# A change to a kernel

A Trainium2 kernel in raw Bass. Each change is traced through the code before it is run; then its result is given, and at the end why.

## The inputs

From the reference program:

~~~python
kernel_name = 'mk_gnn_ffn_d1_gnn_r32_fc9f8d'
~~~

The reference program's inputs, by name, type and shape:

~~~text
x: float32 [3125, 256]
src: int32 [53125]
dst: int32 [53125]
edge_attr3_3x1: float32 [53125, 3, 1]
edge_attr3_5x1: float32 [53125, 5, 1]
edge_attr_64: float32 [53125, 64]
edge_weight1: float32 [53125, 1]
L0_gnn_W_down: float32 [256, 64]
L0_gnn_b_down: float32 [64]
L0_gnn_W_up0: float32 [64, 128]
L0_gnn_b_up0: float32 [128]
L0_gnn_W_up1: float32 [64, 128]
L0_gnn_W_uph: float32 [64, 128]
L0_gnn_W_n1: float32 [384, 256]
L0_gnn_b_n1: float32 [256]
L0_gnn_ln_g: float32 [256]
L0_gnn_ln_b: float32 [256]
L0_gnn_W_n2: float32 [256, 256]
L0_gnn_b_n2: float32 [256]
L0_ffn_W1: float32 [256, 1024]
L0_ffn_b1: float32 [1024]
L0_ffn_Wg: float32 [1024, 8]
L0_ffn_bg: float32 [8]
L0_ffn_Wd: float32 [8, 1024, 256]
L0_ffn_bd: float32 [8, 256]
~~~

## The kernel

This version passes the check below. Parts that the changes do not touch are left out, as marked.

~~~python
import concourse.bass as bass
from concourse import mybir
from contextlib import ExitStack
F32 = mybir.dt.float32
BF16 = mybir.dt.bfloat16
I32 = mybir.dt.int32
ALU = mybir.AluOpType
ACT = mybir.ActivationFunctionType
AX = mybir.AxisListType
N, D, P, E = 3125, 256, 64, 53125
HID, NE = 1024, 8
S3, S5 = 3, 5
PLANES = 1 + S3 + S5
LN_EPS = 1e-5
L = 128
NT = -(-N // L)
# ... lines 17 to 23 stand in the diff
SLOTS = 3
CAP = SLOTS * L
STEP = 8
# ... lines 27 to 29 left out
TILES = CHUNKS * CHUNK
NSUB = TILES // STEP
E_PAD = TILES * L
REC = P + PLANES + 1
R_FAC, R_LOC = P, P + PLANES
ROWS = NB * CAP
BASE_MAX = (NT - 1) * L
MREC = 2 * D + 2
MSLOTS = (N - NE) // L + NE
MSURE = NT // 4 * 4
TAG = 4096
# ... lines 41 to 47 stand in the diff
XBATCH = -(-NT // STEP)
DEPTH = 8
def gnn_moe(nc, x, src, dst, dst_row, dst_at, sph_b, sph_a, rbf, fac, w_down, b_down, w_up0, b_up0, w_up1, w_uph,
            w_n1, b_n1, ln_g, ln_b, w_n2, b_n2, w1, b1, wg, bg, wd, bd, out):
    ctx = ExitStack()
    with ctx:
        def sb(name, shape, dt=F32):
            return ctx.enter_context(nc.sbuf_tensor(name, shape, dt))
        def sem(name):
            return ctx.enter_context(nc.semaphore(name))
        table = nc.dram_tensor("pair_table", [NT * L, P], F32, kind="Internal").ap()
        table3 = nc.dram_tensor("pair_table_parts", [NT * L, 3 * P], BF16, kind="Internal").ap()
        srt = nc.dram_tensor("sorted_edges", [ROWS, REC], F32, kind="Internal").ap()
# ... lines 61 to 64 left out
        arena = sb("arena", [L, 20920])
        work = sb("work", [L, WORK])
        at = 0
# ... lines 68 to 78 left out
        tab3 = early(3 * NT * P // 2).bitcast(BF16).rearrange("p (t j c) -> p t j c", j=3, c=P)
        rest = early(STEP * P).rearrange("p (t c) -> p t c", c=P)
        xn = [early(D).rearrange("p (k d) -> p k d", k=2) for _ in range(2)]
        dstw, ovr, capf = early(TILES), early(TILES), early(TILES)
        dup = dstw
        pairf, val, inv, posb = (early(TILES) for _ in range(4))
        shr = early(TILES).bitcast(I32)
        xst = early(NT * 6).rearrange("p (t s) -> p t s", s=6)
        zcols = ROWS * REC // L // ZREPS
# ... lines 88 to 95 stand in the diff
            at += 2 * SLOTS * REC
        oh6 = []
        for n in range(2):
            oh6.append(arena[:, at:at + 2 * SLOTS * W].rearrange("p (s w) -> p s w", w=W))
            at += 2 * SLOTS * W
        assert at <= 20920
        wd_sb = arena[:, 0:NE * HID // L * D]
        bd_sb = arena[:, NE * HID // L * D:(NE * HID // L + NE) * D]
        at = 0
        def take(n):
            nonlocal at
            at += n
            return work[:, at - n:at]
# ... lines 109 to 113 left out
        keyf = take(TILES)
# ... lines 115 to 118 left out
        prod = take(CHUNK * NKP).rearrange("p (t k) -> p t k", k=NKP)
        nbase, basef = take(NSUB), take(NSUB)
        basei = take(NSUB).bitcast(I32)
        posf = take(TILES)
        posi, cnt_i, cnt_s, rank_i = ([take(CHUNK).bitcast(I32) for _ in range(2)] for _ in range(4))
        rsum = [take(CHUNK) for _ in range(2)]
        assert at <= WORK
        none = sb("none", [1, NK])
        at = 0
# ... lines 128 to 134 stand in the diff
        ht = [take(D).rearrange("p (k n) -> p k n", k=2) for _ in range(2)]
        hx = [take(D).rearrange("p (k n) -> p k n", k=2) for _ in range(2)]
        hh = take(HID).rearrange("p (j n) -> p j n", j=HID // L)
        at_ohs = at
        assert at_ohs >= at_rec
        ohs = [take(2 * SLOTS * BW).rearrange("p (s k w) -> p s k w", k=PLANES, w=W) for _ in range(2)]
        lg = take(NT * NE).rearrange("p (t e) -> p t e", e=NE)
        assert at <= WORK
        at = at_ohs
# ... lines 144 to 146 left out
        at = 0
        le = take(NT * NE).rearrange("p (t e) -> p t e", e=NE)
        ohx, cum, sel = (take((NE + 1) * NT).rearrange("p (e t) -> p e t", t=NT) for _ in range(3))
        zer = take((NE + 1) * NT)
        kcm = take(MSLOTS * NE).rearrange("p (k e) -> p k e", e=NE)
        tix, eix, pad, mpos = (take(NT) for _ in range(4))
        cnt, slf, csl, off = (take(NE + 1) for _ in range(4))
        kex = take(MSLOTS)
        cni, kei, kused, mpi = (take(n).bitcast(I32) for n in (NE + 1, MSLOTS, MSLOTS, NT))
# ... lines 156 to 162 stand in the diff
            return arena[:, at - n:at]
        sp_rbf, sp_x, sp_pair = tail(P), tail(P), tail(P)
        sp_fac = tail(PLANES)
        sp_oh = tail(W)
# ... lines 167 to 173 stand in the diff
        lowb = sb("lowb", [L, L], BF16)
        uppb = sb("uppb", [L, L], BF16)
        keys = sb("keys", [L, NK], BF16)
        keysf = sb("keysf", [L, NB])
        iota_w = sb("iota_w", [L, W])
        wdn = sb("wdn", [L, 2, P])
        bdn_bc = sb("bdn_bc", [L, P])
        bdn_col = sb("bdn_col", [L, 1])
        wup = sb("wup", [L, 3, L])
        bup = sb("bup", [L, 1])
# ... lines 184 to 203 left out
        sp_eq = [sb(f"sp_eq{n}", [L, 1]) for n in range(2)]
# ... lines 205 to 208 left out
        nmr = sb("nmr", [L, NT])
        m1 = sb("m1", [L, NT])
        tok = sb("tok", [L, NT])
# ... lines 212 to 223 stand in the diff
            sp_ld sp_ix sp_gx sp_v sp_in sp_ps sp_add agg_zero sp_a sp_b""".split()
        s = {n: sem(n) for n in names}
        ld_x = [sem(f"ld_x{n}") for n in range(XGRP + 1)]
# ... lines 227 to 230 left out
        ld_ring = [sem(f"ld_ring{n}") for n in range(RING)]
# ... lines 232 to 251 left out
        def stages(bucket, stage, loop):
            def step(n_, i, half):
                for q in range(4):
                    if n_ is None or 4 * n_ + q < PAIRS:
                        bucket(i, 4 * half + q)
                    for lag, run, over in stage[q]:
                        if n_ is None or 0 <= n_ - lag < NT + over:
                            run(2 * i + half - lag, (half - lag) % 2)
            for n_ in range(DEPTH // 2 * 2 + 2):
                step(n_, n_ // 2, n_ % 2)
            with loop(DEPTH // 2 + 1, (NT - 1) // 2) as i:
                step(None, i, 0)
                step(None, i, 1)
            for n_ in range((NT - 1) // 2 * 2, NT + DEPTH):
                step(n_, n_ // 2, n_ % 2)
# ... lines 267 to 284 left out
        def _(sp):
            sp.dma_start(srci[:, :], src).then_inc(s["ld_idx"], 16)
            sp.dma_start(dsti[:, :], dst).then_inc(s["ld_idx"], 16)
            sp.dma_start(basei[:, :], dst_at.broadcast_to([L, NSUB])).then_inc(s["ld_idx"], 16)
            for g in range(XGRP):
                t0, t1 = g * XGRP, min((g + 1) * XGRP, NT - 1)
                sp.dma_start(res[:, t0:t1, :], x[t0 * L:t1 * L, :].rearrange("(t p) d -> p t d", p=L)).then_inc(ld_x[g], 16)
            sp.wait_ge(s["msets"], 1)
            sp.dma_start(res[0:N_TAIL, NT - 1, :], x[N_FULL:N, :]).then_inc(ld_x[XGRP], 16)
            sp.dma_start(facs, fac).then_inc(s["ld_edge"], 16)
            sp.dma_start(sph3, sph_a).then_inc(s["ld_edge"], 16)
            sp.dma_start(sph5, sph_b).then_inc(s["ld_edge"], 16)
            def load_rows(i, par):
                c = 2 * i + par
                if not (isinstance(i, int) and i == 0):
                    sp.wait_ge(s["gx_read"], 2 * c - 2)
                sp.dma_start(rb[par].rearrange("p h t c -> p h (t c)"),
                             rbf.rearrange("(h p t) c -> p h (t c)", p=L, t=STEP)[:, bass.ds(2 * c, 2), :]).then_inc(ld_rb[par], 16)
            def load_near(i, n):
                h = 4 * i + n
                if not (isinstance(i, int) and i == 0):
                    sp.wait_ge(s["abs_v"], h - 3)
                sp.dma_start(near[n], dst_row[bass.ds(h, 1), :].broadcast_to([L, SUB])).then_inc(ld_near[n], 16)
            def load_window(i, n):
                h = 4 * i + n
                lo = sp.value_load(basei[0:1, bass.ds(h, 1)], min_val=0, max_val=BASE_MAX)
                if not (isinstance(i, int) and i == 0):
                    sp.wait_ge(s["gx_ps"], h - 3)
                sp.dma_start(xwin[n], table3[bass.ds(lo, L), :].rearrange("p (j c) -> p j c", j=3)).then_inc(ld_xw[n], 16)
# ... lines 314 to 317 left out
            sp.wait_ge(s["base_set"], 1)
            sp.wait_ge(s["tbl3_out"], 16)
            for n in range(4):
                load_window(0, n)
            with sp.Fori(1, CHUNKS // 2) as i:
                for par in range(2):
                    load_near(i, 2 * par)
                    load_near(i, 2 * par + 1)
                    load_window(i, 2 * par)
                    load_window(i, 2 * par + 1)
# ... lines 328 to 339 stand in the diff
                        sp.wait_ge(s["sp_v"], 2 * (h * STEP + t))
                    sp.dma_start(sp_rbf, rbf.rearrange("(h p t) c -> p h t c", p=L, t=STEP)[:, bass.ds(h, 1), t, :]
                                 .rearrange("p h c -> p (h c)")).then_inc(s["sp_ld"], 16)
                for t in range(STEP):
                    spill_rows(0, t)
                with sp.Fori(1, NSUB) as h:
                    for t in range(STEP):
                        spill_rows(h, t)
            choose(sp, lambda: buckets(sp, load_bucket), general)
            sp.wait_ge(s["nx_ready"], NT)
            sp.dma_start(bd_sb, bd.rearrange("(a e) d -> a (e d)", a=1).broadcast_to([L, NE * D])).then_inc(s["ld_late"], 16)
# ... lines 351 to 353 left out
            sp.wait_ge(s["tok_out"], 16 * NT)
            def load_tile(i, j):
                sp.wait_ge(s["my_sb"], i * 4 + j + 1)
                sp.dma_start(mr[j][:, :], msrt[bass.ds((i * 4 + j) * L, L), :]).then_inc(ld_mr[j], 16)
# ... lines 358 to 360 left out
            sp.wait_ge(s["moe_rdy"], 1)
# ... lines 362 to 365 left out
        def _(gp):
            gp.iota(keysf[:, :], pattern=[[1, NB]], base=0, channel_multiplier=0, allow_small_or_imprecise_dtypes=True).then_inc(s["consts"], 1)
            gp.iota(iota_w[:, :], pattern=[[1, W]], base=0, channel_multiplier=0, allow_small_or_imprecise_dtypes=True).then_inc(s["consts"], 1)
# ... lines 369 to 393 left out
            def spill_gather(c):
                wait_apart(gp, s["sp_ix"], c + 1)
                gp.indirect_dma_start(out=sp_x, out_offset=None, in_=table[:, :],
                                      in_offset=bass.IndirectOffsetOnAxis(ap=sp_idx[:, 0:1], axis=0)).then_inc(s["sp_gx"], 16)
            def roots(n):
                with gp.Fori(0, n) as i:
                    wait_apart(gp, s["ln_m"], 2 * i + 2)
                    gp.tensor_scalar(v2[:, :], mv2[:, :, 1], LN_EPS, None, ALU.add).then_inc(s["ln_e"], 1)
                    wait_apart(gp, s["ln_e"], i + 1)
                    gp.tensor_tensor(r2[:, :], v2[:, :], minus_half[:, :], ALU.pow).then_inc(s["ln_r"], 1)
# ... lines 404 to 431 left out
        def _(act):
# ... lines 433 to 439 left out
            for h in range(2):
                for k, m in enumerate((w_up0, w_up1, w_uph)):
                    loads.append((wup[h * P:(h + 1) * P, k, :], m))
            for o, a in early_loads:
                act.dma_start(o, a).then_inc(s["ld_w0"], 16)
            act.wait_ge(s["zeros_set"], 1)
            for g in range(XGRP + 1):
# ... lines 447 to 453 stand in the diff
                act.wait_ge(s["xn_read"], t + 1)
                act.activation(xnt[:, t, :, :], ps[1 + t % 2][:, 0:D].rearrange("p (k n) -> p k n", k=2), ACT.Copy).then_inc(s["xt_sb"], 1)
# ... lines 456 to 458 left out
            def picks(i, n):
                h = 4 * i + n
                act.wait_ge(ld_near[n], 16 * i + 16)
                if not (isinstance(i, int) and i == 0 and n < 2):
                    act.wait_ge(s["pick_v"], h - 1)
                act.activation(away[n % 2], near[n], ACT.Abs, bias=nbase[:, bass.ds(h, 1)]).then_inc(s["abs_v"], 1)
# ... lines 465 to 467 left out
                act.activation(pick[n].rearrange("p t e -> p (t e)"), away[n % 2], ACT.Relu, bias=1.0, scale=-1.0).then_inc(s["pick_v"], 1)
            def turned_xt(g):
                t0, t1 = g * STEP, min((g + 1) * STEP, NT)
                act.wait_ge(s["pt_ps"], g + 1)
                act.activation(xT[:, 4 * t0:4 * t1, :], ps[3 + g % 2][:, 0:(t1 - t0) * 4 * W].rearrange("p (q w) -> p q w", w=W),
                               ACT.Identity, bias=bdn_col[:, :]).then_inc(s["pt_sb"], 1)
# ... lines 474 to 494 left out
            with act.Fori(1, CHUNKS // 2) as i:
# ... lines 496 to 500 left out
            def take_sums(i, j):
                if j % 2 == 0:
                    return
# ... lines 504 to 519 stand in the diff
                act.activation(hs[par], u[par], ACT.Silu).then_inc(s["sil_out"], 1)
            def turned_h(t, par):
                act.wait_ge(s["th_ps"], t + 1 + 2)
                act.activation(ht[par], ps[5][:, 0:D].rearrange("p (k n) -> p k n", k=2), ACT.Copy).then_inc(s["th_sb"], 1)
            def turned_x(t, par):
                act.wait_ge(s["tx_ps"], t + 1 + 2)
                act.activation(hx[par], ps[5][:, 0:D].rearrange("p (k n) -> p k n", k=2), ACT.Copy).then_inc(s["tx_sb"], 1)
            def gathered(t, par):
                act.wait_ge(s["g4_ps"], t + 1 + 1)
                act.activation(g4[:, :], ps[5][:, D:D + L], ACT.Copy).then_inc(s["g4_sb"], 1)
            def gelus(bank, out_, lo):
                for m in range(HALF):
                    done = act.activation(out_[:, lo + m, :], ps[bank][:, m * L:(m + 1) * L], ACT.Gelu, bias=b1c[:, lo + m:lo + m + 1])
                return done
            def gelu(h):
                def run(t, par):
                    act.wait_ge(s["h_ps"], 2 * t + h + 1)
                    act.wait_ge(s["g4_ps"], t + 1)
# ... lines 538 to 549 stand in the diff
                          zeros_m[:, :].unsqueeze(1).broadcast_to([L, 2 * (MSLOTS + 1), MREC // 2])).then_inc(s["zfill_m"], 16)
            choose(act, fused, general)
            act.wait_ge(s["ex_in"], 1)
# ... lines 553 to 556 left out
            def gelu_m(t, par):
                act.wait_ge(s["mh_ps"], t + 1)
                act.wait_ge(s["my_ps"], t + 1)
# ... lines 560 to 566 left out
            where = last_tiles(act)
            for k in range(MSURE - 2, MSLOTS):
                where(k, lambda: gelu_m(k, k % 2))
# ... lines 570 to 576 stand in the diff
                for k in range(2):
                    done = nc.tensor.transpose(ps[par][:, k * L:(k + 1) * L], src_[:, k * L:(k + 1) * L], ident[:, :])
                return done
# ... lines 580 to 600 left out
            def proj_t(g):
                t0, t1 = g * STEP, min((g + 1) * STEP, NT)
                if g >= 2:
                    pe.wait_ge(s["pt_sb"], g - 1)
# ... lines 605 to 611 stand in the diff
            pe.wait_ge(s["base_ready"], 1)
            nc.tensor.matmul(rank, onesf[0:1, :], none[:, :], start=True, stop=True)
            def count(m, par, k):
# ... lines 615 to 654 left out
            def sums(i, j):
                o, b = j % 2, i * RING + j
                pe.wait_ge(ld_ring[j], 16 * i + 16)
                pe.wait_ge(s["ohs_ready"], b + 1 + 2)
                if j % 2 == 0:
                    pe.wait_ge(s["agg_sb"], i * (RING // 2) + j // 2 + 1)
                for c in range(SLOTS):
                    for h in range(2):
                        done = nc.tensor.matmul(ps[0][h * P:(h + 1) * P, o * BW:(o + 1) * BW], ring[j][:, h, c, 0:P],
# ... lines 664 to 693 stand in the diff
                    done = nc.tensor.matmul(ps[4][:, 0:D], ht[par][:, k, :], wn2[:, k, :], start=(k == 0), stop=(k == 1))
                done.then_inc(s["y_ps"], 1)
            def hidden(out_, a, lo):
                for m in range(HALF):
                    for k in range(2):
                        done = nc.tensor.matmul(out_[:, m * L:(m + 1) * L], w1_sb[:, k, (lo + m) * L:(lo + m + 1) * L],
                                                a[:, k, :], start=(k == 0), stop=(k == 1))
                return done
            def turn_x(t, par, alone=0):
                pe.wait_ge(s["xf_ready"], t + 1)
                pe.wait_ge(s["th_sb"], (min(t + 2, NT) if isinstance(t, int) else t + 2 - alone) + 1)
                if not alone and not (isinstance(t, int) and t < 2):
                    pe.wait_ge(s["g4_sb"], t)
                turn(xf[par], 5).then_inc(s["tx_ps"], 1)
            def lift(h):
                def run(t, par):
                    pe.wait_ge(s["tx_sb"], t + 1 + 2)
                    pe.wait_ge(s["h_sb"], 2 * t + h + 1)
                    hidden(ps[6 + h], hx[par], h * HALF).then_inc(s["h_ps"], 1)
                return run
# ... lines 714 to 720 stand in the diff
                    done = nc.tensor.matmul(ps[5][g:g + L // 4, D:D + L], wgs[:, m, :], hh[:, m, :], start=(m < 4), stop=(m >= 4))
                done.then_inc(s["g4_ps"], 1)
            def logits(t, par, alone=0):
                pe.wait_ge(s["g4_sb"], t + 1 + 1)
                pe.wait_ge(s["y_read"], (min(t + 3, NT) if isinstance(t, int) else t + 3 - 2 * alone) + 1)
# ... lines 726 to 733 stand in the diff
                for h in range(2):
                    done = nc.tensor.matmul(ps[0][h * P:(h + 1) * P, 0:BW], sp_pair, sp_ohs[h].rearrange("p k w -> p (k w)"), start=True, stop=True)
                done.then_inc(s["sp_ps"], 1)
            def general():
                pe.wait_ge(s["pt_sb"], XBATCH)
                with pe.Fori(0, TILES) as c:
# ... lines 740 to 748 stand in the diff
                    lift(0)(t, par)
                    lift(1)(t, par)
                    gate(t, par, alone=1)
                    logits(t, par, alone=1)
# ... lines 753 to 771 left out
            def expert(i, j):
# ... lines 773 to 779 left out
                done.then_inc(s["my_ps"], 1)
# ... lines 781 to 795 left out
        def _(dve):
# ... lines 797 to 814 left out
            dve.tensor_scalar(uppb[:, :], lowf[:, :], -1.0, 1.0, ALU.mult, ALU.add).then_inc(s["base_ready"], 1)
# ... lines 816 to 820 left out
            dve.tensor_scalar(dsti, srci, W - 1, None, ALU.bitwise_and).then_inc(v, 1)
# ... lines 822 to 824 left out
            dve.tensor_scalar(srci, srci, W.bit_length() - 1, None, ALU.logical_shift_right).then_inc(v, 1)
            dve.wait_ge(v, own())
            dve.tensor_copy(locf, dsti)
            dve.tensor_copy(keyf, srci).then_inc(v, 1)
# ... lines 829 to 835 left out
            dve.tensor_scalar(inv, shr, 1.0 / HIGH - 1.0, 1.0, ALU.mult, ALU.add).then_inc(v, 1)
# ... lines 837 to 841 left out
            for d in range(1, STEP):
                dve.tensor_tensor(rows3[2][:, :, d:], rows3[0][:, :, d:], rows3[0][:, :, 0:STEP - d], ALU.is_equal).then_inc(v, 1)
                dve.wait_ge(v, own())
                dve.tensor_tensor(rows3[1][:, :, d:], rows3[1][:, :, d:], rows3[2][:, :, d:], ALU.add).then_inc(v, 1)
                dve.wait_ge(v, own())
            dve.wait_ge(s["msets"], 2)
            def guess(y, v_, var, sm, base):
                dve.tensor_scalar(v_, var, LN_EPS, None, ALU.add).then_inc(sm, 1)
# ... lines 850 to 852 left out
                dve.tensor_scalar(y.bitcast(I32), y.bitcast(I32), -1.0, RSQRT, ALU.mult, ALU.add).then_inc(sm, 1)
                dve.wait_ge(sm, base + 3)
            def rsqrt(y, v_, a, var, sm, base):
                guess(y, v_, var, sm, base)
                for n_ in range(3):
# ... lines 858 to 861 left out
                    dve.scalar_tensor_tensor(y, a, 1.5, y, ALU.add, ALU.mult).then_inc(sm, 1)
# ... lines 863 to 878 left out
            def take_tab(g):
                t0, t1 = g * STEP, min((g + 1) * STEP, NT)
                dve.wait_ge(s["pr_ps"], t1)
                dve.tensor_tensor(tab[:, t0:t1, :], ps[3 + g % 2][:, 0:(t1 - t0) * P].rearrange("p (t c) -> p t c", c=P),
                                  bdn_bc[:, :].unsqueeze(1).broadcast_to([L, t1 - t0, P]), ALU.add).then_inc(s["tab_v"], 1)
                dve.wait_ge(s["tab_v"], 4 * g + 1)
                dve.tensor_copy(tab3[:, t0:t1, 0, :], tab[:, t0:t1, :]).then_inc(s["tab_v"], 1)
                dve.wait_ge(s["tab_v"], 4 * g + 2)
                dve.tensor_tensor(rest[:, 0:t1 - t0, :], tab[:, t0:t1, :], tab3[:, t0:t1, 0, :], ALU.subtract).then_inc(s["tab_v"], 1)
                dve.wait_ge(s["tab_v"], 4 * g + 3)
                dve.tensor_copy(tab3[:, t0:t1, 1, :], rest[:, 0:t1 - t0, :]).then_inc(s["tab_v"], 1)
                dve.wait_ge(s["tab_v"], 4 * g + 4)
                dve.tensor_tensor(tab3[:, t0:t1, 2, :], rest[:, 0:t1 - t0, :], tab3[:, t0:t1, 1, :], ALU.subtract).then_inc(s["tab_sb"], 1)
# ... lines 892 to 924 left out
            def edge_rows(i, par):
# ... lines 926 to 941 left out
                dve.tensor_tensor(posf[:, cols], rank_i[par], posb[:, cols], ALU.add).then_inc(s["rank_v"], 1)
# ... lines 943 to 945 left out
                dve.scalar_tensor_tensor(posi[par], ovr[:, cols], float(1 << 20), posf[:, cols], ALU.mult, ALU.add).then_inc(s["pos_ready"], 1)
# ... lines 947 to 953 left out
            def add_x(t):
                row = res[:, bass.ds(t, 1), :].rearrange("p a d -> p (a d)")
                dve.tensor_scalar(row, row, r1[:, bass.ds(t, 1)], nmr[:, bass.ds(t, 1)], ALU.mult, ALU.add).then_inc(s["x_up"], 1)
# ... lines 957 to 983 left out
            dve.tensor_reduce(flaw[:, 2:3], dstw, AX.X, ALU.min).then_inc(v, 1)
# ... lines 985 to 988 left out
            dve.tensor_reduce(mxo[:, :], flaw[:, 0:3], AX.X, ALU.max).then_inc(s["sum_in"], 1)
            dve.wait_ge(s["ld_w"], 16 * 17)
            dve.wait_ge(s["x_up"], NT)
            dve.tensor_tensor(res[:, :, :], res[:, :, :], bn2[:, :].unsqueeze(1).broadcast_to([L, NT, D]), ALU.add)
            dve.wait_ge(s["sum_ps"], 1)
# ... lines 994 to 1000 stand in the diff
                dve.wait_ge(ld_ring[j], 16 * i + 16)
                slots = ring[j].rearrange("p m s r -> p (m s) r")
                dve.tensor_tensor(oh6[o], slots[:, :, R_LOC:R_LOC + 1].broadcast_to([L, 2 * SLOTS, W]),
                                  iota_w[:, :].unsqueeze(1).broadcast_to([L, 2 * SLOTS, W]), ALU.is_equal).then_inc(s["oh_w"], 1)
                dve.wait_ge(s["oh_w"], b + 1)
                dve.wait_ge(s["agg_ps"], b + 1 + RING - 2)
                dve.tensor_tensor(ohs[o], oh6[o].unsqueeze(2).broadcast_to([L, 2 * SLOTS, PLANES, W]),
                                  slots[:, :, R_FAC:R_FAC + PLANES].unsqueeze(3).broadcast_to([L, 2 * SLOTS, PLANES, W]),
                                  ALU.mult).then_inc(s["ohs_ready"], 1)
            def next_hot(i, j):
                if not isinstance(i, int) or i * RING + j + 1 < PAIRS:
                    hot(i + (j + 1) // RING, (j + 1) % RING)
            def pairx(t, par, general=False):
# ... lines 1014 to 1029 stand in the diff
                    t, par = h
                    dve.wait_ge(s["n1_ps"], t + 1 + 2)
                    dve.wait_ge(s["sil_out"], t + 1)
                    dve.tensor_tensor(u[par], ps[3][:, 0:D], bn1[:, :], ALU.add).then_inc(s["n1_read"], 1)
                if g:
                    take_g(*g)
                if f:
                    t, par = f
                    row = res[:, bass.ds(t, 1), :].rearrange("p a d -> p (a d)")
                    dve.wait_ge(s["y_ps"], t + 1)
                    dve.tensor_tensor(row, row, ps[4][:, 0:D], ALU.add).then_inc(s["y_read"], 1)
                if h:
                    t, par = h
                    dve.wait_ge(s["n1_read"], t + 1 + 1)
                    dve.bn_stats(st[0][:, :], u[par]).then_inc(sm, 1)
                if f:
                    t, par = f
                    wait_apart(dve, s["y_read"], t + 1 + 1)
                    dve.bn_stats(st[1][:, :], row).then_inc(sm, 1)
# ... lines 1049 to 1051 left out
                if h:
                    dve.bn_aggr(mv2[:, 0, :], st[0][:, :]).then_inc(s["ln_m"], 1)
                if f:
                    dve.bn_aggr(mv2[:, 1, :], st[1][:, :]).then_inc(s["ln_m"], 1)
                if not (h and f):
                    dve.sem_inc(s["ln_m"], 1)
                dve.wait_ge(s["ln_m"], 2 * n_ + 2)
# ... lines 1059 to 1063 left out
            def rows_out(n_, h, f):
                wait_apart(dve, s["ln_v"], 3 * n_ + 3)
                dve.wait_ge(s["ln_r"], n_ + 1)
                if h:
                    t, par = h
                    dve.scalar_tensor_tensor(u[par], u[par], r2[:, 0:1], bet[:, :], ALU.mult, ALU.add).then_inc(s["sil_in"], 1)
                if f:
                    t, par = f
                    row = res[:, bass.ds(t, 1), :].rearrange("p a d -> p (a d)")
                    dve.wait_ge(s["tx_ps"], t + 1)
                    dve.tensor_scalar(xf[par], row, mv2[:, 1, 0:1], r2[:, 1:2], ALU.subtract, ALU.mult).then_inc(s["xf_ready"], 1)
                    dve.tensor_scalar(hid[:, bass.ds(t, 1), :].rearrange("p a d -> p (a d)"), row, mv2[:, 1, 0:1], r2[:, 1:2],
                                      ALU.subtract, ALU.mult).then_inc(s["hid_v"], 1)
                    dve.wait_ge(s["hid_v"], t + 1)
                if h:
                    dve.wait_ge(s["sil_in"], h[0] + 1)
            def there(t, par):
                return (t, par) if not isinstance(t, int) or 0 <= t < NT else None
            def norm_in(t, par):
                if not isinstance(t, int) or t < NT + 2:
# ... lines 1084 to 1086 left out
            def norm_out(t, par):
                rows_out(t, there(t, par), there(t - 2, par))
            def take_g(t, par):
# ... lines 1090 to 1096 stand in the diff
                dve.tensor_scalar(sp_idx[:, :], col(dstf), 1.0, None, ALU.mult).then_inc(s["sp_ix"], 1)
                dve.tensor_scalar(sp_fac[:, 0:1], col(facs), 1.0, None, ALU.mult)
                dve.tensor_scalar(sp_fac[:, 1:1 + S3], sph3[:, bass.ds(c, 1), :].rearrange("p a s -> p (a s)"), col(facs), None, ALU.mult)
                dve.tensor_scalar(sp_fac[:, 1 + S3:PLANES], sph5[:, bass.ds(c, 1), :].rearrange("p a s -> p (a s)"), col(facs), None, ALU.mult)
                dve.tensor_scalar(sp_oh, iota_w[:, :], col(locf), None, ALU.is_equal).then_inc(s["sp_v"], 1)
                dve.wait_ge(s["sp_v"], 2 * c + 1)
                dve.wait_ge(s["sp_ld"], 16 * c + 16)
# ... lines 1104 to 1113 stand in the diff
                        done = dve.tensor_scalar(sp_key[h], sp_oh, sp_eq[h][:, :], None, ALU.mult)
                    done.then_inc(s["sp_b"], 1)
                    dve.wait_ge(s["sp_b"], n_ + 1)
                    for h in range(2):
                        done = dve.tensor_tensor(sp_ohs[h], sp_key[h].unsqueeze(1).broadcast_to([L, PLANES, W]),
# ... lines 1119 to 1127 stand in the diff
                with dve.Fori(0, TILES) as c:
# ... lines 1129 to 1136 stand in the diff
                    take_g(t, par)
                tiles(dve, NT, tile)
            def fast():
# ... lines 1140 to 1142 left out
            dve.wait_ge(s["g_read"], NT + 3)
# ... lines 1144 to 1147 left out
            dve.tensor_reduce(m1[:, :], lg[:, :, :], AX.X, ALU.max).then_inc(v, 1)
# ... lines 1149 to 1153 left out
            dve.scalar_tensor_tensor(lg[:, :, :], lg[:, :, :], -float(NE), e9[:, 0:NE].unsqueeze(1).broadcast_to([L, NT, NE]),
                                     ALU.mult, ALU.add).then_inc(v, 1)
            dve.wait_ge(v, own())
            dve.tensor_reduce(eix[:, :], lg[:, :, :], AX.X, ALU.min).then_inc(v, 1)
            dve.wait_ge(v, own())
            dve.tensor_scalar(eix[:, :], eix[:, :], float(NE), None, ALU.add).then_inc(v, 1)
            dve.tensor_scalar(pad[:, :], tok[:, :], float(N), None, ALU.is_ge).then_inc(v, 1)
            own()
            dve.wait_ge(v, own())
            dve.tensor_scalar(tix[:, :], eix[:, :], -1.0, float(NE), ALU.mult, ALU.add).then_inc(v, 1)
# ... lines 1164 to 1166 left out
            dve.tensor_tensor(eix[:, :], eix[:, :], tix[:, :], ALU.add).then_inc(v, 1)
            dve.wait_ge(v, own())
            keys3 = [L, NE + 1, NT]
            dve.tensor_tensor(ohx[:, :, :], eix[:, :].unsqueeze(1).broadcast_to(keys3), e9[:, :].unsqueeze(2).broadcast_to(keys3),
                              ALU.is_equal).then_inc(s["ohx_ready"], 1)
            dve.tensor_scalar(recs[:, :, 2 * D + 1], tok[:, :], -1.0, float(TAG), ALU.mult, ALU.add)
            dve.wait_ge(s["ex_out"], 1)
            dve.tensor_reduce(m1[:, :], le[:, :, :], AX.X, ALU.add).then_inc(v, 1)
# ... lines 1175 to 1179 left out
            dve.tensor_tensor_scan(flat, ps[7][:, 0:cells], zer[:, :], 0.0, ALU.add, ALU.add).then_inc(v, 1)
# ... lines 1181 to 1189 left out
            dve.tensor_scalar(cni[:, :], cnt[:, :], float(L - 1), None, ALU.add).then_inc(v, 1)
# ... lines 1191 to 1195 left out
            dve.tensor_tensor_scan(csl[:, :], slf[:, :], zer[:, 0:NE + 1], 0.0, ALU.add, ALU.add).then_inc(v, 1)
# ... lines 1197 to 1203 left out
            dve.tensor_tensor(cum[:, :, :], cum[:, :, :], ps[6][:, 0:cells].rearrange("p (e t) -> p e t", t=NT), ALU.add).then_inc(v, 1)
            dve.wait_ge(v, own())
            dve.tensor_tensor(cum[:, :, :], cum[:, :, :], off[:, :].unsqueeze(2).broadcast_to(keys3), ALU.add).then_inc(v, 1)
# ... lines 1207 to 1209 left out
            dve.tensor_reduce(mpos[:, :], sel[:, :, :].rearrange("p e t -> p t e"), AX.X, ALU.add).then_inc(v, 1)
# ... lines 1211 to 1216 left out
            dve.tensor_reduce(kex[:, :], kcm[:, :, :], AX.X, ALU.add).then_inc(v, 1)
# ... lines 1218 to 1220 left out
            def finish(i, j, first=False):
# ... lines 1222 to 1227 left out
                dve.wait_ge(s["my_ps"], t + 1 + 2)
                dve.tensor_tensor(yo[par], ps[6 + par][:, 0:D], bd_sb[:, bass.ds(ex * D, D)], ALU.add).then_inc(s["my_v"], 1)
                dve.wait_ge(s["my_v"], t + 1)
                dve.scalar_tensor_tensor(yo[par], yo[par], mr[j][:, 2 * D:2 * D + 1], mr[j][:, D:2 * D],
                                         ALU.mult, ALU.add).then_inc(s["my_sb"], 1)
# ... lines 1233 to 1278 left out
~~~

## The check

Each version is built for the chip and then run in the instruction-level simulator with its race detector on. The run must end, and the outputs must be finite and agree with the reference within bounds. A version can fail by a data race, a semaphore race, a deadlock, NaN or inf, wrong values, a read of memory that it has not written, or a refusal by the build. The simulator fills memory that was never written with NaN and refuses most reads of bytes that still belong to an earlier tile.

## Change 1, to the kernel above

~~~diff
--- before.py
+++ after.py
@@ -17,7 +17,7 @@
 N_FULL = N // L * L
 N_TAIL = N - N_FULL
 W = 16
-NB = -(-N // (2 * W)) * 2
+NB = NT * (L // W)
 PAIRS = NB // 2
 NK, NKP = PAIRS + 1, PAIRS + 2
 HIGH = 1 << 12
@@ -41,7 +41,7 @@
 HALF = HID // L // 2
 RING = 8
 RSQRT = float(0x5f3759df)
-ZREPS = 84
+ZREPS = 80
 WORK = 10632
 BW = PLANES * W
 XGRP = 5
@@ -88,8 +88,8 @@
         assert at + zcols <= 20920
         zeros = arena[:, 20920 - zcols:20920]
         xnt = hid.rearrange("p t (k n) -> p t k n", k=2)
-        agg = arena[:, 0:(PAIRS + 2) * BW].rearrange("p (q s w) -> p q s w", s=PLANES, w=W)
-        at = (PAIRS + 2) * BW
+        agg = arena[:, 0:PAIRS * BW].rearrange("p (q s w) -> p q s w", s=PLANES, w=W)
+        at = PAIRS * BW
         ring = []
         for n in range(RING):
             ring.append(arena[:, at:at + 2 * SLOTS * REC].rearrange("p (m s r) -> p m s r", m=2, r=REC))
@@ -128,7 +128,7 @@
         nx = [take(4 * BW) for _ in range(2)]
         sq = [take(2 * 8 * 4 * W).rearrange("p (h s n) -> p h s n", h=2, s=8) for _ in range(2)]
         at_node = at
-        node = [take(3 * L).rearrange("p (k q h w) -> p k q h w", k=3, q=4, h=2) for _ in range(2)]
+        node = [take(3 * L).rearrange("p (k n) -> p k n", k=3) for _ in range(2)]
         u = [take(D) for _ in range(2)]
         xf = [take(D) for _ in range(2)]
         hs = [take(D) for _ in range(2)]
@@ -156,7 +156,7 @@
         assert at <= at_node
         hh2 = [hh, work[:, at:at + HID].rearrange("p (j n) -> p j n", j=HID // L)]
         assert at + HID <= at_node
-        at = (PAIRS + 2) * BW
+        at = PAIRS * BW
         def tail(n):
             nonlocal at
             at += n
@@ -167,7 +167,7 @@
         sp_key = [tail(W) for _ in range(2)]
         sp_ohs = [tail(BW).rearrange("p (k w) -> p k w", w=W) for _ in range(2)]
         zeros_m = sb("zeros_m", [L, MREC // 2])
-        xT = sb("xT", [L, PAIRS + 2, W])
+        xT = sb("xT", [L, PAIRS, W])
         ident = sb("ident", [L, L])
         onesf = sb("onesf", [L, L])
         lowf = sb("lowf", [L, L])
@@ -212,12 +212,14 @@
         e9 = sb("e9", [L, NE + 1])
         kio = sb("kio", [L, MSLOTS])
         oix = [sb(f"oix{n}", [L, 1], I32) for n in range(4)]
-        ps = [ctx.enter_context(nc.psum_tensor(f"bank{n}", [L, 512], F32)) for n in range(8)]
+        ps = [ctx.enter_context(nc.psum_tensor(f"bank{n}", [L, 512], F32)) for n in (0, 3, 4, 5, 6, 7)]
+        halves = ctx.enter_context(nc.psum_tensor("bank12", [L, 2, 512], F32))
+        ps[1:1] = [halves[:, 0, :], halves[:, 1, :]]
         names = """turns ld_idx ld_edge ld_w0 ld_w ld_late zfill zfill_m zeros_set msets consts tbl_out v
             xn_ready xn_read xt_sb pr_ps tab_v tab_sb tbl3_out x_up pt_ps pt_sb
             oh_ready rank_done rank_read base_ready base_set abs_v pick_v gx_ps gx_read flds_v flds_a place_v rank_v pos_ready sum_in sum_ps spill_set
             oh_w ohs_ready agg_ps agg_sb
-            nx_ready up_ps up_sb red_sb n1_ps n1_read ln_m ln_e ln_r ln_v hid_v sil_in sil_out th_ps th_sb y_ps y_read
+            nx_ready up_ps left_sb up_sb red_sb n1_ps n1_read ln_m ln_e ln_r ln_v hid_v sil_in sil_out th_ps th_sb y_ps y_read
             xf_ready tx_ps tx_sb h_ps h_sb g4_ps g4_sb g_ps g_read
             ex_in ex_out ohx_ready rk_ps tok_rdy moe_rdy tok_out
             mt_ps mt_sb mh_ps mh_sb my_ps my_v my_sb
@@ -328,12 +330,12 @@
                     load_rows(i, par)
             for par in range(2):
                 sp.wait_ge(scat[par], CHUNK * 16 * (CHUNKS // 2))
-            by_pair = srt.rearrange("(b m p s) r -> b p m s r", b=PAIRS, m=2, s=SLOTS)
+            by_pair = srt.rearrange("(t m q p s) r -> t q p m s r", t=NT, m=2, q=4, s=SLOTS)
             def load_bucket(i, j):
                 b = i * RING + j
                 if not (isinstance(i, int) and i == 0):
                     sp.wait_ge(s["agg_ps"], b + 1)
-                sp.dma_start(ring[j], by_pair[bass.ds(b, 1), :, :, :, :].rearrange("b p m s r -> (b p) m s r")).then_inc(ld_ring[j], 16)
+                sp.dma_start(ring[j], by_pair[bass.ds(2 * i + j // 4, 1), j % 4, :, :, :, :].rearrange("t p m s r -> (t p) m s r")).then_inc(ld_ring[j], 16)
             def general():
                 def spill_rows(h, t):
                     if not (isinstance(h, int) and h == 0 and t == 0):
@@ -447,7 +449,7 @@
                 act.wait_ge(ld_x[g], 16)
             act.dma_start(srt.rearrange("(p a) r -> p (a r)", p=L).rearrange("p (n c) -> p n c", c=zcols),
                           zeros.unsqueeze(1).broadcast_to([L, ZREPS, zcols])).then_inc(s["zfill"], 16)
-            for n_, k in (("agg_sb", 1), ("up_sb", 2), ("sil_out", 2), ("th_sb", 1), ("tx_sb", 2), ("g4_sb", 1),
+            for n_, k in (("agg_sb", 1), ("up_sb", 1), ("sil_out", 2), ("th_sb", 1), ("tx_sb", 2), ("g4_sb", 1),
                           ("h_sb", 2), ("mt_sb", 2), ("mh_sb", 2)):
                 act.sem_inc(s[n_], k)
             for t in range(NT):
@@ -504,16 +506,15 @@
                 act.wait_ge(s["agg_ps"], i * RING + j + 1 + RING)
                 act.activation(agg[:, bass.ds(i * RING + j - 1, 2), :, :].rearrange("p q s w -> p (q s w)"),
                                ps[0][:, 0:2 * BW], ACT.Copy).then_inc(s["agg_sb"], 1)
-            def squares(h):
-                def run(t, par):
-                    act.wait_ge(s["up_ps"], 2 * t + h + 1 + 4)
-                    act.wait_ge(s["n1_ps"], t + 1)
-                    act.activation(node[par][:, 0, :, h, :], ps[1][:, 0:4 * W].rearrange("p (q w) -> p q w", q=4),
-                                   ACT.Identity, bias=bup[:, :])
-                    act.activation(sq[par][:, h, 0:S3, :], ps[1][:, 4 * W:4 * W * (1 + S3)].rearrange("p (s n) -> p s n", s=S3), ACT.Square)
-                    act.activation(sq[par][:, h, S3:S3 + S5, :], ps[2][:, 0:4 * W * S5].rearrange("p (s n) -> p s n", s=S5),
-                                   ACT.Square).then_inc(s["up_sb"], 1)
-                return run
+            def squares(t, par):
+                act.wait_ge(s["up_ps"], t + 1 + 2)
+                act.wait_ge(s["n1_ps"], t + 1)
+                act.activation(sq[par][:, 0, PLANES - 2, :], ps[3][:, D:D + 4 * W], ACT.Square)
+                act.activation(sq[par][:, 1, PLANES - 2, :], ps[4][:, D + NE:D + NE + 4 * W], ACT.Square).then_inc(s["left_sb"], 1)
+                act.activation(node[par][:, 0, :].rearrange("p (h n) -> p h n", h=2), halves[:, :, 0:4 * W], ACT.Identity, bias=bup[:, :])
+                act.activation(sq[par][:, :, 0:S3, :].rearrange("p h s n -> p h (s n)"), halves[:, :, 4 * W:4 * W * (1 + S3)], ACT.Square)
+                act.activation(sq[par][:, :, S3:PLANES - 2, :].rearrange("p h s n -> p h (s n)"), halves[:, :, 4 * W * (1 + S3):],
+                               ACT.Square).then_inc(s["up_sb"], 1)
             def silu(t, par):
                 act.wait_ge(s["sil_in"], t + 1)
                 act.wait_ge(s["th_ps"], t + 1)
@@ -538,12 +539,12 @@
                     gelus(6 + h, hh, h * HALF).then_inc(s["h_sb"], 1)
                 return run
             def fused():
-                stages(take_sums, (((2, squares(0), 0),), ((4, turned_h, 0), (7, gathered, 0), (6, gelu(0), 0)), ((2, squares(1), 0),),
+                stages(take_sums, (((2, squares, 0),), ((7, gathered, 0), (4, turned_h, 0), (6, gelu(0), 0)), (),
                                    ((3, silu, 0), (6, gelu(1), 0), (5, turned_x, 0))), act.Fori)
             def general():
                 act.wait_ge(s["sp_add"], TILES * PAIRS)
                 def tile(t, par):
-                    for run in (squares(0), squares(1), silu, turned_h, turned_x, gelu(0), gelu(1), gathered):
+                    for run in (squares, silu, turned_h, turned_x, gelu(0), gelu(1), gathered):
                         run(t, par)
                 tiles(act, NT, tile)
             act.dma_start(msrt.rearrange("(p a) r -> p (a r)", p=L).rearrange("p (n c) -> p n c", c=MREC // 2),
@@ -570,7 +571,7 @@
                 where(k + 1, lambda: turned_m(k + 1, (k + 1) % 2))
         @block.tensor
         def _(pe):
-            for n_, k in (("agg_ps", RING), ("up_ps", 4), ("n1_ps", 2), ("th_ps", 2), ("tx_ps", 2), ("g4_ps", 1), ("my_ps", 2)):
+            for n_, k in (("agg_ps", RING), ("up_ps", 2), ("n1_ps", 2), ("th_ps", 2), ("tx_ps", 2), ("g4_ps", 1), ("my_ps", 2)):
                 pe.sem_inc(s[n_], k)
             pe.wait_ge(s["consts"], 10)
             def turn(src_, par):
@@ -605,7 +606,7 @@
                 for h in range(2):
                     for k in range(2):
                         done = nc.tensor.matmul(ps[3 + g % 2][h * P:(h + 1) * P, 0:(t1 - t0) * 4 * W], wdn[:, k, :],
-                                                xnt[:, t0:t1, k, :].rearrange("p t (q h w) -> p h t q w", q=4, h=2)[:, h, :, :, :],
+                                                xnt[:, t0:t1, k, :].rearrange("p t (h n) -> p h t n", h=2)[:, h, :, :],
                                                 start=(k == 0), stop=(k == 1))
                 done.then_inc(s["pt_ps"], 1)
             rank = ps[0][:, 0:NK]
@@ -664,30 +665,43 @@
                                                 ohs[o][:, h * SLOTS + c, :, :].rearrange("p k w -> p (k w)"),
                                                 start=(c == 0), stop=(c == SLOTS - 1))
                 done.then_inc(s["agg_ps"], 1)
-            def up(h):
-                def run(t, par):
-                    pe.wait_ge(s["nx_ready"], t + 1)
-                    pe.wait_ge(s["up_sb"], 2 * t + h + 2)
-                    rows = slice(h * P, (h + 1) * P)
-                    for bank, lo, k, a, n_ in ((1, 0, 0, 0, 1), (1, 1, 1, 1, S3), (2, 0, 2, 1 + S3, S5)):
-                        done = nc.tensor.matmul(ps[bank][:, 4 * W * lo:4 * W * (lo + n_)], wup[rows, k, :],
+            def up(t, par, alone=0):
+                pe.wait_ge(s["nx_ready"], t + 1)
+                pe.wait_ge(s["up_sb"], t + 1)
+                if alone:
+                    pe.wait_ge(s["n1_read"], t + 1)
+                    pe.wait_ge(s["y_read"], t + 1)
+                    pe.wait_ge(s["g_read"], t + 3)
+                else:
+                    if not (isinstance(t, int) and t < 1):
+                        pe.wait_ge(s["n1_read"], t)
+                    if not (isinstance(t, int) and t < 4):
+                        pe.wait_ge(s["y_read"], t - 2)
+                for k, a, n_, spots in ((2, PLANES - 1, 1, ((3, D), (4, D + NE))), (0, 0, 1, ((1, 0), (2, 0))),
+                                        (1, 1, S3, ((1, 4 * W), (2, 4 * W))), (2, 1 + S3, S5 - 1, ((1, 4 * W * (1 + S3)), (2, 4 * W * (1 + S3))))):
+                    for h, (bank, lo) in enumerate(spots):
+                        rows = slice(h * P, (h + 1) * P)
+                        done = nc.tensor.matmul(ps[bank][:, lo:lo + 4 * W * n_], wup[rows, k, :],
                                                 nx[par][rows, 4 * W * a:4 * W * (a + n_)], start=True, stop=True)
-                    done.then_inc(s["up_ps"], 1)
-                return run
-            def n1(t, par):
-                pe.wait_ge(s["red_sb"], 2 * t + 2)
+                done.then_inc(s["up_ps"], 1)
+            def n1(t, par, alone=0):
+                pe.wait_ge(s["red_sb"], t + 1)
                 pe.wait_ge(s["n1_read"], t + 1)
+                pe.wait_ge(s["left_sb"], min(t + 2, NT) if isinstance(t, int) else t + 2 - alone)
                 for k in range(3):
-                    done = nc.tensor.matmul(ps[3][:, 0:D], node[par][:, k, :, :, :].rearrange("p q h w -> p (q h w)"),
+                    done = nc.tensor.matmul(ps[3][:, 0:D], node[par][:, k, :],
                                             wn1[:, k, :], start=(k == 0), stop=(k == 2))
                 done.then_inc(s["n1_ps"], 1)
             def turn_h(t, par, alone=0):
                 pe.wait_ge(s["sil_out"], t + 1 + 2)
                 pe.wait_ge(s["tx_sb"], t + 1 + alone)
+                if not alone and not (isinstance(t, int) and t < 3):
+                    pe.wait_ge(s["g4_sb"], t - 1)
                 turn(hs[par], 5).then_inc(s["th_ps"], 1)
             def n2(t, par, alone=0):
                 pe.wait_ge(s["th_sb"], t + 1 + 1)
                 pe.wait_ge(s["y_read"], t + 1)
+                pe.wait_ge(s["left_sb"], min(t + 3, NT) if isinstance(t, int) else t + 3 - 2 * alone)
                 if alone:
                     pe.wait_ge(s["g_read"], t + 3)
                 for k in range(2):
@@ -714,7 +728,7 @@
             def gate(t, par, alone=0):
                 pe.wait_ge(s["h_sb"], 2 * t + 2 + 2)
                 pe.wait_ge(s["tx_sb"], (min(t + 2, NT) if isinstance(t, int) else t + 2 - alone) + 2)
-                pe.wait_ge(s["th_sb"], (min(t + 4, NT) if isinstance(t, int) else t + 4 - 3 * alone) + 1)
+                pe.wait_ge(s["th_sb"], (min(t + 3, NT) if isinstance(t, int) else t + 3 - 2 * alone) + 1)
                 pe.wait_ge(s["g4_sb"], t + 1)
                 for m in range(HID // L):
                     g = m % 4 * (L // 4)
@@ -726,8 +740,8 @@
                 pe.wait_ge(s["g_read"], t + 3)
                 nc.tensor.matmul(ps[4][:, D:D + NE], g4[:, :], fours[:, :], start=True, stop=True).then_inc(s["g_ps"], 1)
             def fused():
-                stages(sums, (((2, up(0), 0),), ((3, n1, 0), (4, turn_h, 0), (7, gate, 0), (6, lift(0), 0)),
-                              ((2, up(1), 0), (4, n2, 0), (7, logits, 0)), ((6, lift(1), 0), (5, turn_x, 0))), pe.Fori)
+                stages(sums, (((2, up, 0),), ((3, n1, 0), (7, gate, 0), (6, lift(0), 0), (4, turn_h, 0)),
+                              ((4, n2, 0), (7, logits, 0)), ((6, lift(1), 0), (5, turn_x, 0))), pe.Fori)
             def spill_sums(c, q):
                 n_ = c * PAIRS + q
                 pe.wait_ge(s["sp_in"], n_ + 1)
@@ -740,9 +754,8 @@
                     with pe.Fori(0, PAIRS) as q:
                         spill_sums(c, q)
                 def tile(t, par):
-                    up(0)(t, par)
-                    up(1)(t, par)
-                    n1(t, par)
+                    up(t, par, alone=1)
+                    n1(t, par, alone=1)
                     turn_h(t, par, alone=1)
                     n2(t, par, alone=1)
                     turn_x(t, par, alone=1)
@@ -994,7 +1007,6 @@
             dve.tensor_scalar(spill[:, :], ps[7][0:1, 0:1], 0.0, None, ALU.is_gt).then_inc(s["spill_set"], 1)
             for par in range(2):
                 dve.wait_ge(scat[par], CHUNK * 16 * (CHUNKS // 2))
-            dve.memset(agg[:, PAIRS:PAIRS + 2, :, :], 0.0)
             def hot(i, j):
                 o, b = j % 2, i * RING + j
                 dve.wait_ge(s["ohs_ready"], b + 1)
@@ -1014,16 +1026,15 @@
                 if not general:
                     last = 2 * t + 2
                     dve.wait_ge(s["agg_sb"], (min(last, PAIRS // 2) if isinstance(t, int) else last) + 1)
-                dve.wait_ge(s["up_ps"], 2 * t + 2)
+                dve.wait_ge(s["up_ps"], t + 1)
                 dve.tensor_tensor(nx[par].rearrange("p (s q w) -> p q s w", s=PLANES, q=4), agg[:, bass.ds(4 * t, 4), :, :],
                                   xT[:, bass.ds(4 * t, 4), :].unsqueeze(2).broadcast_to([L, 4, PLANES, W]), ALU.mult).then_inc(s["nx_ready"], 1)
-            def norms(h):
-                def run(t, par):
-                    dve.wait_ge(s["up_sb"], 2 * t + h + 1 + 2)
-                    for k, a, n_ in ((1, 0, S3), (2, S3, S5)):
-                        done = dve.tensor_reduce(node[par][:, k, :, h, :], sq[par][:, h, a:a + n_, :].rearrange("p s (q w) -> p q w s", q=4), AX.X, ALU.add)
-                    done.then_inc(s["red_sb"], 1)
-                return run
+            def norms(t, par):
+                dve.wait_ge(s["up_sb"], t + 1 + 1)
+                for k, a, n_ in ((1, 0, S3), (2, S3, S5)):
+                    done = dve.tensor_reduce(node[par][:, k, :].rearrange("p (h n) -> p h n", h=2),
+                                             sq[par][:, :, a:a + n_, :].rearrange("p h s n -> p h n s"), AX.X, ALU.add)
+                done.then_inc(s["red_sb"], 1)
             def rows_in(n_, h, f, g=None):
                 sm, k = s["ln_v"], 3 * n_
                 if h:
@@ -1090,7 +1101,7 @@
                 dve.wait_ge(s["g_ps"], t + 1)
                 dve.tensor_tensor(lg[:, bass.ds(t, 1), :], ps[4][:, D:D + NE].unsqueeze(1), bgr[:, :].unsqueeze(1), ALU.add).then_inc(s["g_read"], 1)
             def fused():
-                stages(next_hot, (((1, pairx, 0),), ((2, norms(0), 0),), ((3, norm_in, 5),), ((3, norm_out, 2), (2, norms(1), 0))), dve.Fori)
+                stages(next_hot, (((1, pairx, 0),), (), ((3, norm_in, 5),), ((3, norm_out, 2), (2, norms, 0))), dve.Fori)
             def spill_tile(c):
                 def col(a):
                     return a[:, bass.ds(c, 1)]
@@ -1104,10 +1115,10 @@
                 dve.wait_ge(s["sp_gx"], 16 * c + 16)
                 dve.tensor_tensor(sp_pair, sp_x, sp_rbf, ALU.mult).then_inc(s["sp_v"], 1)
                 wait_apart(dve, s["sp_v"], 2 * c + 2)
-                with dve.Fori(0, PAIRS) as q:
-                    n_ = c * PAIRS + q
+                def spill_pair(t, q):
+                    n_ = c * PAIRS + 4 * t + q
                     for h in range(2):
-                        done = dve.tensor_tensor(sp_eq[h][:, :], col(keyf), keysf[:, bass.ds(2 * q + h, 1)], ALU.is_equal)
+                        done = dve.tensor_tensor(sp_eq[h][:, :], col(keyf), keysf[:, bass.ds(8 * t + 4 * h + q, 1)], ALU.is_equal)
                     done.then_inc(s["sp_a"], 1)
                     dve.wait_ge(s["sp_a"], n_ + 1)
                     for h in range(2):
@@ -1119,9 +1130,12 @@
                                                  sp_fac.unsqueeze(2).broadcast_to([L, PLANES, W]), ALU.mult)
                     done.then_inc(s["sp_in"], 1)
                     dve.wait_ge(s["sp_ps"], n_ + 1)
-                    row = agg[:, bass.ds(q, 1), :, :].rearrange("p q s w -> p (q s w)")
+                    row = agg[:, bass.ds(4 * t + q, 1), :, :].rearrange("p q s w -> p (q s w)")
                     dve.tensor_tensor(row, row, ps[0][:, 0:BW], ALU.add).then_inc(s["sp_add"], 1)
                     dve.wait_ge(s["sp_add"], n_ + 1)
+                with dve.Fori(0, NT) as t:
+                    for q in range(4):
+                        spill_pair(t, q)
             def general():
                 dve.memset(agg[:, 0:PAIRS, :, :], 0.0).then_inc(s["agg_zero"], 1)
                 dve.wait_ge(s["agg_zero"], 1)
@@ -1129,8 +1143,7 @@
                     spill_tile(c)
                 def tile(t, par):
                     pairx(t, par, general=True)
-                    for run in (norms(0), norms(1)):
-                        run(t, par)
+                    norms(t, par)
                     for n_, h, f in ((2 * t, (t, par), None), (2 * t + 1, None, (t, par))):
                         rows_in(n_, h, f)
                         rows_out(n_, h, f)
~~~

### Trace

1. The diff, hunk by hunk.
- NB goes from 196 to `NT * (L // W)` = 200, so PAIRS 98→100, NK 101, NKP 102. ZREPS 84→80.
- `agg`, `xT` and the tail offset drop their `+ 2`. `node` becomes `[k, n]`.
- PSUM: banks 1 and 2 become one tensor, `halves`. Semaphore `left_sb` is new.
- `by_pair`, `load_bucket`, `proj_t` and the spill path pair bucket 8t+q with 8t+4+q.
- ACT: `squares` is merged, `up_sb` is seeded with 1, and `gathered` moves ahead of `turned_h`.
- PE: `up` is merged and puts plane 8 in ps[3] and ps[4]. `up_ps` is seeded with 2. `n1`, `turn_h`, `n2` and `gate` waits change, and `turn_h` goes last in its slot.
- DVE: the `agg` memset goes, and `norms` is merged.

2. Sizes. ROWS = 200·384 = 76800. Per partition 76800·74/128 = 44400 = 80·555, so `zcols` divides exactly (the old 43512/84 = 518). `agg` is 100·144 = 14400 columns, as 98+2 was, and ring, tail and `xT` keep their sizes. `zeros` grows by 37 columns and `prod` by 2·CHUNK; parts of both sums are left out, so neither assert can be totalled. PSUM is six single banks plus one 4 KiB tensor: 8 banks exactly. One semaphore more is small.

3. Does the new pairing agree everywhere? `(t m q p s)` gives bucket 8t+4m+q. For b = 8i+j, `2 * i + j // 4` and `j % 4` give t and q: b=13 gives t=3, q=1, and 4t+q=13. `proj_t` splits each 128 nodes into h and 64, so `xT[4t+q, w]` on half h is node 128t+64h+16q+w, which is bucket 8t+4h+q. `node` column 64h+16q+w is natural order. The spill path compares `8 * t + 4 * h + q`, at most 199. Sorting positions go by bucket and are not altered in the diff. They agree.

4. The removed memset: who writes pairs 98 and 99? `stages` runs n=0..9, then `Fori(5, 12)` for n=10..23, then n=24..32. At n=24 all q pass `4 * n_ + q < 100`, so `take_sums` writes pairs 98 and 99. `pairx(24)` waits agg_sb min(50,50)+1 = 51, which is seed 1 plus 50 increments. They are filled with real sums, from a zero-filled `srt` where a bucket is empty.

5. Shapes of the merged work. Bank columns are 0:64 plane 0, 64:256 planes 1–3 and 256:512 planes 4–7; plane 8 is ps[3][256:320] and ps[4][264:328]. Every matmul output stays in one bank. `sq` indices 0–2, 3–6 and 7 cover all eight. ACT reads `halves` as two runs 512 apart, and the Trainium skill (Advanced Engine Details) allows one instruction to read several banks. h=0 goes to banks 3 and 1, h=1 to banks 4 and 2, so the two row tiles never write one bank together, the collision the PSUM page warns of.

6. Bank 3. In step n PE runs up(n-2), then n1(n-3). For up(t) the last earlier n1 is n1(t-2). `n1_read` is seeded 1 (DVE waits t+1+1 after its own increment), so `wait n1_read >= t` means t-2 has been read. `up_sb >= t+1` with seed 1 means squares(t-1) is done. n1(t) follows up(t+1), and `left_sb >= t+2` means squares(t+1) has left the bank; at t=24 the minimum gives 25, the total. DVE reads only after n1. Ordered both ways.

7. Bank 4, the suspicious one: up(t) waits only `y_read >= t - 2`, tile t-4, while n2(t-3) has already been issued in PE step t+1. May DVE read y(t-3) during up(t)? That read is in DVE step t+2 (`there(t - 2)` in `norm_in`, lag 3). In that step `rows_in` first waits n1_ps >= t+2, meaning n1(t-1), and PE issues it after up(t). The TensorE page states that MATMULs complete in program order, so the read comes after up(t). ACT's plane-8 read is covered too: n1(t-1) itself waits left_sb >= t+1, squares(t). The read of y(t-4) is awaited by up(t). `take_g` stands between h and f in `rows_in`, so it is enclosed by the same two points. For t<4 there is no earlier y. The gap closes.

8. n2(t) comes after up(t+2), and its left_sb >= t+3 is squares(t+2). logits(t) follows n2(t+3), so plane 8 is clear. `start=True` clears the bank's bits, but in banks 3 and 4 each accumulating group is issued contiguously, so no partial sum is lost there.

9. Deadlock? squares(t+1) needs up_ps t+4, up(t+1) with seed 2, and n1_ps t+2, n1(t-1) with seed 2. Both precede n1(t), which waits for it. First trips: up(0) passes `up_sb` on its seed; squares(0) needs up_ps 3 and n1_ps 1; up(1) needs up_sb 2; squares(1) needs n1_ps 2, the seed; n1(0) needs left_sb 2. norms(t) waits up_sb t+2, squares(t), and n1 waits red_sb t+1. No cycle.

10. Buffer reuse. squares(t) waits n1(t-2), which waited red_sb of norms(t-2), so `sq` and `node` of that parity are free. pairx(t) waits up_ps t+1, up(t-2), for `nx`.

11. Bank 5. gate(n-7) now precedes turn_h(n-4), so its th_sb n-3 means turned_h(n-5), the previous step. turn_h(t) adds g4_sb >= t-1, gathered(t-3) = n-7, which ACT now runs before turned_h. lift(0)(n-6) needs gelu(0)(n-7), a step earlier. turn_x waits for turned_h(n-4) and gathered(n-7). At the tail n=30, gate(23) needs tx_sb 27 = 24+3, which is reached.

12. General path: up waits n1_read t+1, y_read t+1 and g_read t+3, all tile t-1; left_sb is t+1 for n1 and n2; gate's th_sb is t+2, tile t. Each is met in the per-tile order. The spill count n_ = 100c+4t+q still runs in sequence with PE.

13. Forecast. Riskiest is up(t) into bank 4 with y(t-3) unread; it is closed by DVE's wait on n1_ps before that read, together with n1's left_sb wait. What stays open are the unprinted parts of the space sums and unprinted users of `up_sb` or ps[1] and ps[2]. No printed line leads to a failure, so a pass is expected.

Verdict before the run: it passes the check (chance of passing: 80 in 100).

### Result

The version passed the check. It also gave the right result on a Trainium2 chip.

## Why change 1 passed

A near version failed with a data race:

~~~text
PsumBankConflict: PSUM bank conflict (core 0): PE WRITE(bank3) and the earlier PE WRITE(bank3) both use PSUM bank 3, partitions 0-31, and nothing orders them: the earlier instruction is PE instruction #2253 and engine PE is only synchronized with PE instructions through #2246. PSUM collision: two Tensor Engine matmuls from different row tiles (stationary operands at SBUF partitions 0 and 64, tiling mode 64x128) write the same PSUM bank quadrant (partitions 0-127 and 0-127) without ordering. The PE array runs different row tiles of one tiling mode concurrently; on trn2 this is NRT error 1004 (PSUM_COLLISION) at 4 or more fp32 columns per matmul and silently wrong sums at 1-2 columns.
[cut]
~~~

From that version to this one:

~~~diff
--- before.py
+++ after.py
@@ -213,5 +213,7 @@
         kio = sb("kio", [L, MSLOTS])
         oix = [sb(f"oix{n}", [L, 1], I32) for n in range(4)]
-        ps = [ctx.enter_context(nc.psum_tensor(f"bank{n}", [L, 512], F32)) for n in range(8)]
+        ps = [ctx.enter_context(nc.psum_tensor(f"bank{n}", [L, 512], F32)) for n in (0, 3, 4, 5, 6, 7)]
+        halves = ctx.enter_context(nc.psum_tensor("bank12", [L, 2, 512], F32))
+        ps[1:1] = [halves[:, 0, :], halves[:, 1, :]]
         names = """turns ld_idx ld_edge ld_w0 ld_w ld_late zfill zfill_m zeros_set msets consts tbl_out v
             xn_ready xn_read xt_sb pr_ps tab_v tab_sb tbl3_out x_up pt_ps pt_sb
@@ -508,10 +510,9 @@
                 act.wait_ge(s["up_ps"], t + 1 + 2)
                 act.wait_ge(s["n1_ps"], t + 1)
-                both = [ps[n][:, 0:512].rearrange("p (h n) -> p h n", h=2) for n in (1, 2)]
-                act.activation(sq[par][:, :, PLANES - 2, :], ps[3][:, D:D + 2 * 4 * W].rearrange("p (h n) -> p h n", h=2),
-                               ACT.Square).then_inc(s["left_sb"], 1)
-                act.activation(node[par][:, 0, :].rearrange("p (h n) -> p h n", h=2), both[0][:, :, 0:4 * W], ACT.Identity, bias=bup[:, :])
-                act.activation(sq[par][:, :, 0:S3, :].rearrange("p h s n -> p h (s n)"), both[0][:, :, 4 * W:], ACT.Square)
-                act.activation(sq[par][:, :, S3:PLANES - 2, :].rearrange("p h s n -> p h (s n)"), both[1],
+                act.activation(sq[par][:, 0, PLANES - 2, :], ps[3][:, D:D + 4 * W], ACT.Square)
+                act.activation(sq[par][:, 1, PLANES - 2, :], ps[4][:, D + NE:D + NE + 4 * W], ACT.Square).then_inc(s["left_sb"], 1)
+                act.activation(node[par][:, 0, :].rearrange("p (h n) -> p h n", h=2), halves[:, :, 0:4 * W], ACT.Identity, bias=bup[:, :])
+                act.activation(sq[par][:, :, 0:S3, :].rearrange("p h s n -> p h (s n)"), halves[:, :, 4 * W:4 * W * (1 + S3)], ACT.Square)
+                act.activation(sq[par][:, :, S3:PLANES - 2, :].rearrange("p h s n -> p h (s n)"), halves[:, :, 4 * W * (1 + S3):],
                                ACT.Square).then_inc(s["up_sb"], 1)
             def silu(t, par):
@@ -668,9 +669,16 @@
                 pe.wait_ge(s["nx_ready"], t + 1)
                 pe.wait_ge(s["up_sb"], t + 1)
-                if alone or not (isinstance(t, int) and t == 0):
-                    pe.wait_ge(s["n1_read"], t + alone)
-                for bank, at_, k, a, n_ in ((3, D, 2, PLANES - 1, 1), (1, 0, 0, 0, 1), (1, 4 * W, 1, 1, S3), (2, 0, 2, 1 + S3, S5 - 1)):
-                    for h in range(2):
-                        lo = at_ + h * (4 * W if bank == 3 else 4 * 4 * W)
+                if alone:
+                    pe.wait_ge(s["n1_read"], t + 1)
+                    pe.wait_ge(s["y_read"], t + 1)
+                    pe.wait_ge(s["g_read"], t + 3)
+                else:
+                    if not (isinstance(t, int) and t < 1):
+                        pe.wait_ge(s["n1_read"], t)
+                    if not (isinstance(t, int) and t < 4):
+                        pe.wait_ge(s["y_read"], t - 2)
+                for k, a, n_, spots in ((2, PLANES - 1, 1, ((3, D), (4, D + NE))), (0, 0, 1, ((1, 0), (2, 0))),
+                                        (1, 1, S3, ((1, 4 * W), (2, 4 * W))), (2, 1 + S3, S5 - 1, ((1, 4 * W * (1 + S3)), (2, 4 * W * (1 + S3))))):
+                    for h, (bank, lo) in enumerate(spots):
                         rows = slice(h * P, (h + 1) * P)
                         done = nc.tensor.matmul(ps[bank][:, lo:lo + 4 * W * n_], wup[rows, k, :],
@@ -694,4 +702,5 @@
                 pe.wait_ge(s["th_sb"], t + 1 + 1)
                 pe.wait_ge(s["y_read"], t + 1)
+                pe.wait_ge(s["left_sb"], min(t + 3, NT) if isinstance(t, int) else t + 3 - 2 * alone)
                 if alone:
                     pe.wait_ge(s["g_read"], t + 3)
~~~

The easiest place to break was the merged `up`. Its two halves use stationary operands `wup[rows, k, :]` at partitions 0 and 64, so they are different row tiles. The PSUM page says that two TensorE writes from different row tiles of one tiling mode into one bank and quadrant collide, and that software must keep them apart; the message states the same rule.

The near version looped `for h in range(2)` over one `bank` and only moved the column `lo`. Both halves of plane 8 thus went to bank 3, at column D and at D + 4 * W. The message reports two PE writes to bank 3 from partitions 0 and 64 in mode 64x128, likely that pair. Banks 1 and 2 had the same form there, though no run reports them.

Here `for h, (bank, lo) in enumerate(spots)` sends h=0 to banks 3 and 1, and h=1 to banks 4 and 2. `halves` lets one ACT instruction still read banks 1 and 2 together.

The price is the h=1 half of plane 8 in bank 4, beside y and the gate logits. `y_read` in `up` and `left_sb` in `n2` guard it. For the y still unread, DVE first waits `n1_ps`, and that n1 was issued after `up`; matmuls complete in program order.

The trace in hindsight. The forecast was right. Step 5 decided it: h=0 goes to banks 3 and 1, h=1 to 4 and 2, the property that the near version lacked. Step 7 closed the cost in bank 4.

One side remark in step 7 is false: "For t<4 there is no earlier y". `n2` of tile 0 runs in PE step 4 and `up` of tile 3 in step 5, so y(0) can be unread then. The same `n1_ps` wait covers it, since DVE waits for 5 before reading y(0), which is n1(2), issued after up(3).

The `take_g` remark rests on left-out lines that set its tile. The pass settles the two untotalled space sums and the unprinted users of `up_sb`, ps[1] and ps[2].

To carry over. Then check every other user of the bank that receives the second half.
